# A change to a kernel

A Trainium2 kernel in Tile for eight cores. Each change is traced through the code before it is run; then its result is given, and at the end why.

## The inputs

From the reference program:

~~~python
kernel_name = 'mk_audio_tower_d1_tok_audfeat256_r4_fd2af5'
~~~

The reference program's inputs, by name, type and shape, before any split over the cores:

~~~text
x: bfloat16 [32, 750, 64]
L0_tok_w: bfloat16 [5, 1, 64]
L0_tok_b: bfloat16 [64]
L0_tok_gamma: bfloat16 [64]
L0_tok_beta: bfloat16 [64]
L0_tok_alpha: bfloat16 [64]
L0_attn_f_in_w: bfloat16 [256, 64]
L0_attn_f_conv_w: bfloat16 [128, 4]
L0_attn_f_conv_b: bfloat16 [128]
L0_attn_f_xproj_w: bfloat16 [48, 128]
L0_attn_f_dt_w: bfloat16 [128, 16]
L0_attn_f_dt_b: bfloat16 [128]
L0_attn_f_A_log: bfloat16 [128, 16]
L0_attn_f_D: bfloat16 [128]
L0_attn_f_out_w: bfloat16 [64, 128]
L0_attn_b_in_w: bfloat16 [256, 64]
L0_attn_b_conv_w: bfloat16 [128, 4]
L0_attn_b_conv_b: bfloat16 [128]
L0_attn_b_xproj_w: bfloat16 [48, 128]
L0_attn_b_dt_w: bfloat16 [128, 16]
L0_attn_b_dt_b: bfloat16 [128]
L0_attn_b_A_log: bfloat16 [128, 16]
L0_attn_b_D: bfloat16 [128]
L0_attn_b_out_w: bfloat16 [64, 128]
L0_ffn_gate_w: bfloat16 [64, 8]
L0_ffn_gate_b: bfloat16 [8]
L0_ffn_W1: bfloat16 [8, 64, 128]
L0_ffn_b1: bfloat16 [8, 128]
L0_ffn_W2: bfloat16 [8, 128, 64]
L0_ffn_b2: bfloat16 [8, 64]
~~~

## The kernel

This version passes the check below. Lines that stand in the diff are not repeated here, as marked.

~~~python
# ... lines 1 to 6 stand in the diff
ALU = mybir.AluOpType
PSUM = bass.MemoryType.PSUM
DRAM = bass.MemoryType.DRAM
T = 375
K = 188
TP = 2 * K
R = 192
NB = 4
NG = 4
NS = 16
E = 8
P4 = 94
def input_shard_spec():
    return {"x": (("core_a", "core_b", "hbm"), None, None)}
def kernel(tc, ins, outs):
    nc = tc.nc
    out = outs[0]
    with tc.tile_pool(name="cst", bufs=1) as cst, \
            tc.tile_pool(name="wk", bufs=2) as wk, \
            tc.tile_pool(name="it", bufs=2) as it, \
# ... lines 27 to 140 stand in the diff
                wt[:, j, :, :], self.inw[d][:, 0:1, :].broadcast_to([128, 2, 64]), cwf[:, j:j + 1])
        nc.vector.tensor_copy(wt[:, 4, :, :], self.inw[d][:, 1:2, :].broadcast_to([128, 2, 64]))
        ps = self.gps([128, 5, 128], BF)
        for j in range(5):
            nc.tensor.transpose(ps[:, j, :], flat(wt[:, j, :, :]), self.idb[:])
        wT = cst.tile([128, 5, 128], BF, name="wT" + d)
        nc.vector.tensor_copy(wT[:], ps[:])
        ps2 = self.gps([128, 512], BF)
# ... lines 149 to 181 stand in the diff
            nc.tensor.matmul(pc[:].rearrange("c (q k) -> c q k", q=2), self.dg[:, k, :], rhs,
                             start=(k == 0), stop=(k == 4))
        st = wk.tile([128, 6], F32, name="st")
        nc.vector.bn_stats(st[:], pc[:, 0:T])
        mv = wk.tile([128, 4], F32, name="mv")
        nc.vector.bn_aggr(mv[:, 0:2], st[:])
        nc.vector.tensor_add(mv[:, 0:1], mv[:, 0:1], self.pc[:, 5:6])
        nc.vector.scalar_tensor_tensor(mv[:, 1:2], mv[:, 0:1], mv[:, 0:1], mv[:, 1:2], ALU.mult, ALU.add)
        pm = self.gps([128, 4])
# ... lines 191 to 269 stand in the diff
            src = pd[:].rearrange("c (q k) -> c q k", q=2)
            if not fwd:
                src = src[:, ::-1, :]
            nc.scalar.activation(dl[:, :, b, :], src, ACT.Softplus, bias=w["db"])
        nc.vector.tensor_add(dp[:], dl[:, 0, :, :], dl[:, 1, :, :])
        for b in range(2):
            uv = U[:, b, :].rearrange("c (q k) -> c q k", q=2)
            if not fwd:
                uv = uv[:, ::-1, :]
# ... lines 279 to 313 stand in the diff
        t1 = it.tile([128, NG, 2 * R], BF, name="t1")
        nc.vector.tensor_tensor(flat(t1[:]), flat(af[:, 1]), flat(bt[:, 0]), ALU.mult)
        apf = flat(ap[:])
# ... lines 317 to 324 stand in the diff
                                             0.0, ALU.mult, ALU.add)
            else:
                nc.vector.tensor_tensor_scan(hs[:, o - 1:o - 1 + 2 * R][:, ::-1],
# ... lines 328 to 461 stand in the diff
~~~

## The check

Each version is built for the chip and then run in the instruction-level simulator with its race detector on. The run must end, and the outputs must be finite and agree with the reference within bounds. A version can fail by a data race, a semaphore race, a deadlock, NaN or inf, wrong values, a read of memory that it has not written, or a refusal by the build. The simulator fills memory that was never written with NaN and refuses most reads of bytes that still belong to an earlier tile. Tile gives a tile its slot at its first write; tiles of one tag take their slots in the order in which the code first writes them, while other ready work may be reordered; a deadlock over slots is found when the kernel is built. The race detector takes semaphore waits and drains, with what follows from them, as order. Queue order serves between TensorE's matmuls and transposes, except in the row-tile case below; on another engine it does not order a compute instruction's write after an earlier compute instruction's read, whatever the distance. It also counts as data races, when nothing orders them, two engines on one PSUM bank and 32-partition quadrant, reads included; two matmuls from different row tiles of one tiling mode into one bank and quadrant; and two Pool instructions in which different Q7 cores both read or both write the same 16 partitions, the cores being counted from each operand's start partition. A wait on an engine's compute instruction covers its earlier compute instructions. Most reads of SBUF or PSUM bytes last written under another tensor's name are refused, padding included.

## Change 1, to the kernel above

~~~diff
--- before.py
+++ after.py
@@ -1,6 +1,7 @@
 import concourse.bass as bass
 import concourse.tile as tile
 from concourse import mybir
+from concourse.replica_groups import get_cc_xor_peer_info
 BF = mybir.dt.bfloat16
 F32 = mybir.dt.float32
 ACT = mybir.ActivationFunctionType
@@ -27,114 +28,133 @@
             tc.tile_pool(name="dr", bufs=1, space=DRAM) as dr, \
             tc.tile_pool(name="pg", bufs=3, space=PSUM) as pg, \
             tc.tile_pool(name="pb", bufs=2, space=PSUM) as pb, \
-            tc.tile_pool(name="py", bufs=3, space=PSUM) as py:
-        Kern(nc, tc, ins, out, cst, wk, it, dr, pg, pb, py).run()
+            tc.tile_pool(name="po", bufs=1, space=PSUM) as po, \
+            tc.tile_pool(name="py", bufs=2, space=PSUM) as py:
+        Kern(nc, tc, ins, out, cst, wk, it, dr, pg, pb, po, py).run()
 def flat(ap):
     n = len(ap.shape)
     names = " ".join("abcdefg"[: n - 1])
     return ap.rearrange("p %s -> p (%s)" % (names, names)) if n > 2 else ap
 class Kern:
-    def __init__(self, nc, tc, ins, out, cst, wk, it, dr, pg, pb, py):
+    def __init__(self, nc, tc, ins, out, cst, wk, it, dr, pg, pb, po, py):
         self.__dict__.update(locals())
     def gps(self, shape, dt=F32):
         return self.pg.tile(shape, dt, name="g", tag="g")
+    def exp_table(self):
+        self.nc.scalar.preload_act_table_set("natural_log_exp_and_others")
     def setup(self):
         nc, cst, ins = self.nc, self.cst, self.ins
-        self.xr = cst.tile([125, NB, 6 * 64], BF, name="xr")
-        for h in range(2):
-            nc.sync.dma_start(
-                self.xr[:, 2 * h:2 * h + 2, :],
-                ins["x"][2 * h:2 * h + 2, :, :].rearrange("b (p j) c -> p b (j c)", j=6))
-        self.prow = cst.tile([9, 2, 64], BF, name="prow")
-        for h in range(2):
-            nc.scalar.dma_start(self.prow[0:5, h, :], ins["L0_tok_w"][:, 0, :])
-            for r, nm in enumerate(("b", "gamma", "beta", "alpha")):
-                eng = nc.scalar if r % 2 else nc.gpsimd
-                eng.dma_start(self.prow[5 + r:6 + r, h, :],
-                              ins["L0_tok_" + nm][:].rearrange("(o c) -> o c", o=1))
-        dirs = ("f", "b")
-        self.inw, self.cw, self.al, self.xp, self.dtw, self.ow = {}, {}, {}, {}, {}, {}
-        self.vrow = cst.tile([6, 128], BF, name="vrow")
-        for q, d in enumerate(dirs):
-            pre = "L0_attn_%s_" % d
-            self.inw[d] = cst.tile([128, 2, 64], BF, name="inw" + d)
-            nc.sync.dma_start(self.inw[d][:], ins[pre + "in_w"][:, :].rearrange("(s p) c -> p s c", p=128))
-            self.cw[d] = cst.tile([128, 4], BF, name="cw" + d)
-            nc.sync.dma_start(self.cw[d][:], ins[pre + "conv_w"][:, :])
-            self.xp[d] = cst.tile([48, 128], BF, name="xp" + d)
-            nc.sync.dma_start(self.xp[d][:], ins[pre + "xproj_w"][:, :])
-            self.dtw[d] = cst.tile([128, 16], BF, name="dtw" + d)
-            nc.sync.dma_start(self.dtw[d][:], ins[pre + "dt_w"][:, :])
-            for r, nm in enumerate(("conv_b", "dt_b", "D")):
-                nc.sync.dma_start(self.vrow[3 * q + r:3 * q + r + 1, :],
-                                  ins[pre + nm][:].rearrange("(o c) -> o c", o=1))
-            self.al[d] = cst.tile([128, 16], BF, name="al" + d)
-            nc.sync.dma_start(self.al[d][:], ins[pre + "A_log"][:, :])
-            self.ow[d] = cst.tile([64, 128], BF, name="ow" + d)
-            nc.sync.dma_start(self.ow[d][:], ins[pre + "out_w"][:, :])
-        self.w1 = cst.tile([65, E, 128], BF, name="w1")
-        nc.gpsimd.dma_start(self.w1[0:64, :, :], ins["L0_ffn_W1"][:, :, :].rearrange("e c h -> c e h"))
-        nc.gpsimd.dma_start(self.w1[64:65, :, :], ins["L0_ffn_b1"][:, :].rearrange("(o e) h -> o e h", o=1))
-        self.w2 = cst.tile([128, E, 64], BF, name="w2")
-        nc.gpsimd.dma_start(self.w2[:], ins["L0_ffn_W2"][:, :, :].rearrange("e h c -> h e c"))
-        self.b2 = cst.tile([1, E * 64], BF, name="b2")
-        nc.gpsimd.dma_start(self.b2[:], ins["L0_ffn_b2"][:, :].rearrange("(o e) c -> o (e c)", o=1))
-        self.gw = cst.tile([65, E], BF, name="gw")
-        nc.gpsimd.dma_start(self.gw[0:64, :], ins["L0_ffn_gate_w"][:, :])
-        nc.gpsimd.dma_start(self.gw[64:65, :], ins["L0_ffn_gate_b"][:].rearrange("(o e) -> o e", o=1))
+        V = nc.vector
+        self.xr = [cst.tile([125, 2, 6 * 64], BF, name="xr%d" % i) for i in range(2)]
+        def load_x(eng, i):
+            eng.dma_start(self.xr[i][:],
+                          ins["x"][2 * i:2 * i + 2, :, :].rearrange("b (p j) c -> p b (j c)", j=6))
+        def row(ap):
+            return ap.rearrange("(o c) -> o c", o=1)
+        load_x(nc.sync, 0)
+        self.prow = cst.tile([9, 64], BF, name="prow")
+        nc.scalar.dma_start(self.prow[0:5, :], ins["L0_tok_w"][:, 0, :])
+        for r, nm in enumerate(("b", "gamma", "beta", "alpha")):
+            (nc.scalar if r % 2 else nc.sync).dma_start(self.prow[5 + r:6 + r, :], row(ins["L0_tok_" + nm][:]))
         idf = cst.tile([128, 128], F32, name="idf")
         nc.gpsimd.memset(idf[:], 0.0)
         nc.gpsimd.affine_select(out=idf[:], in_=idf[:], compare_op=ALU.not_equal, fill=1.0, base=0,
                                 pattern=[[-1, 128]], channel_multiplier=1)
         self.idb = cst.tile([128, 128], BF, name="idb")
-        nc.vector.tensor_copy(self.idb[:], idf[:])
+        V.tensor_copy(self.idb[:], idf[:])
+        self.inw, self.cw, self.al, self.xp, self.dtw, self.ow, self.vrow = {}, {}, {}, {}, {}, {}, {}
+        for d in ("f", "b"):
+            pre = "L0_attn_%s_" % d
+            e1, e2 = (nc.sync, nc.gpsimd) if d == "f" else (nc.sync, nc.sync)
+            self.inw[d] = cst.tile([128, 2, 64], BF, name="inw" + d)
+            self.cw[d] = cst.tile([128, 4], BF, name="cw" + d)
+            self.xp[d] = cst.tile([48, 128], BF, name="xp" + d)
+            self.dtw[d] = cst.tile([128, 16], BF, name="dtw" + d)
+            self.vrow[d] = cst.tile([3, 128], BF, name="vrow" + d)
+            self.al[d] = cst.tile([128, 16], BF, name="al" + d)
+            self.ow[d] = cst.tile([64, 128], BF, name="ow" + d)
+            e1.dma_start(self.inw[d][:], ins[pre + "in_w"][:, :].rearrange("(s p) c -> p s c", p=128))
+            e2.dma_start(self.cw[d][:], ins[pre + "conv_w"][:, :])
+            for r, nm in enumerate(("conv_b", "dt_b", "D")):
+                (e1 if r == 1 else e2).dma_start(self.vrow[d][r:r + 1, :], row(ins[pre + nm][:]))
+            e1.dma_start(self.xp[d][:], ins[pre + "xproj_w"][:, :])
+            e2.dma_start(self.dtw[d][:], ins[pre + "dt_w"][:, :])
+            e2.dma_start(self.al[d][:], ins[pre + "A_log"][:, :])
+            e1.dma_start(self.ow[d][:], ins[pre + "out_w"][:, :])
+            if d == "f":
+                load_x(nc.sync, 1)
+        self.w1 = cst.tile([128, E, 128], BF, name="w1")
+        self.gw = cst.tile([128, E], BF, name="gw")
+        for s in range(2):
+            nc.sync.dma_start(self.w1[64 * s:64 * s + 64, :, :], ins["L0_ffn_W1"][:, :, :].rearrange("e c h -> c e h"))
+            nc.sync.dma_start(self.gw[64 * s:64 * s + 64, :], ins["L0_ffn_gate_w"][:, :])
+        self.b1 = cst.tile([1, E, 128], BF, name="b1")
+        nc.sync.dma_start(self.b1[:], ins["L0_ffn_b1"][:, :].rearrange("(o e) h -> o e h", o=1))
+        self.w2 = cst.tile([128, E, 64], BF, name="w2")
+        nc.sync.dma_start(self.w2[:], ins["L0_ffn_W2"][:, :, :].rearrange("e h c -> h e c"))
+        self.b2 = cst.tile([1, E * 64], BF, name="b2")
+        nc.sync.dma_start(self.b2[:], ins["L0_ffn_b2"][:, :].rearrange("(o e) c -> o (e c)", o=1))
+        self.gb = cst.tile([P4, E], BF, name="gb")
+        nc.sync.dma_start(self.gb[:], ins["L0_ffn_gate_b"][:].partition_broadcast(P4))
         self.bof = cst.tile([128, 128], F32, name="bof")
-        nc.vector.memset(self.bof[:], 0.0)
-        nc.vector.memset(self.bof[0:64, 0:64], 1.0 / 64)
-        nc.vector.memset(self.bof[64:128, 64:128], 1.0 / 64)
+        V.memset(self.bof[:], 0.0)
+        V.memset(self.bof[0:64, 0:64], 1.0 / 64)
+        V.memset(self.bof[64:128, 64:128], 1.0 / 64)
         self.bob = cst.tile([128, 128], BF, name="bob")
-        nc.vector.tensor_copy(self.bob[:], self.bof[:])
+        V.tensor_copy(self.bob[:], self.bof[:])
         self.cen = cst.tile([128, 128], BF, name="cen")
-        nc.vector.tensor_sub(self.cen[:], idf[:], self.bof[:])
-        self.ones = cst.tile([16, 128], BF, name="ones")
-        nc.vector.memset(self.ones[:], 1.0)
+        V.tensor_sub(self.cen[:], idf[:], self.bof[:])
+        self.ones = cst.tile([16, TP], BF, name="ones")
+        V.memset(self.ones[:], 1.0)
+        self.zero = cst.tile([1, 512], BF, name="zero")
+        V.memset(self.zero[:], 0.0)
         self.eps3 = cst.tile([128, 1], F32, name="eps3")
-        nc.vector.memset(self.eps3[:], 1e-3)
+        V.memset(self.eps3[:], 1e-3)
         self.eps5 = cst.tile([128, 1], F32, name="eps5")
-        nc.vector.memset(self.eps5[:], 1e-5)
-        nc.scalar.preload_act_table_set("natural_log_exp_and_others")
+        V.memset(self.eps5[:], 1e-5)
+        self.exp_table()
         self.xT = [cst.tile([128, 756], BF, name="xT%d" % i) for i in range(2)]
         self.h = [cst.tile([128, TP], BF, name="h%d" % i) for i in range(2)]
         self.xn = [cst.tile([128, 384], BF, name="xn%d" % i) for i in range(2)]
         for i in range(2):
-            nc.vector.memset(self.xT[i][:, 0:1], 0.0)
-            nc.vector.memset(self.xT[i][:, 751:756], 0.0)
-            nc.vector.memset(self.h[i][:, T:TP], 0.0)
-            nc.vector.memset(self.xn[i][:], 0.0)
-        self.dtu = [cst.tile([128, 2, 2, R], BF, name="dtu%d" % i) for i in range(4)]
-        self.apair = [cst.tile([128, NG, 2, R], F32, name="apair%d" % i) for i in range(2)]
-        self.afl = [cst.tile([128, 2, NG, 2, R], BF, name="afl%d" % i) for i in range(2)]
-        self.hs = [cst.tile([128, NG * 2 * R + 4], BF, name="hs%d" % i) for i in range(2)]
-        self.stg = [cst.tile([16, 2, 2, 2, R], BF, name="stg%d" % i) for i in range(2)]
-        for t in self.dtu + self.apair + self.afl + self.hs + self.stg:
-            nc.gpsimd.memset(t[:], 0.0)
-        pp = self.gps([128, 16], BF)
-        nc.tensor.transpose(pp[:, 0:9], flat(self.prow[:]), self.idb[0:9, 0:9])
+            V.memset(self.xT[i][:, 0:1], 0.0)
+            V.memset(self.xT[i][:, 751:756], 0.0)
+            V.memset(self.h[i][:, T:TP], 0.0)
+            V.memset(self.xn[i][:, 0:3], 0.0)
+            V.memset(self.xn[i][:, 3 + TP:], 0.0)
+        pp = self.gps([128, 16])
+        prow2 = cst.tile([9, 2, 64], BF, name="prow2")
+        V.tensor_copy(prow2[:], self.prow[:].rearrange("r (o c) -> r o c", o=1).broadcast_to([9, 2, 64]))
+        nc.tensor.matmul(pp[:, 0:9], flat(prow2[:]), self.idb[0:9, 0:9], start=True, stop=True)
         self.pc = cst.tile([128, 9], F32, name="pc")
-        nc.vector.tensor_copy(self.pc[:], pp[:, 0:9])
-        self.oma = cst.tile([128, 1], F32, name="oma")
-        nc.vector.tensor_scalar(self.oma[:], self.pc[:, 8:9], -1.0, 1.0, ALU.mult, ALU.add)
-        pv = self.gps([128, 16], BF)
-        nc.tensor.transpose(pv[:, 0:6], self.vrow[:], self.idb[0:6, 0:6])
-        self.vc = cst.tile([128, 6], F32, name="vc")
-        nc.vector.tensor_copy(self.vc[:], pv[:, 0:6])
+        V.tensor_copy(self.pc[:], pp[:, 0:9])
         self.dg = cst.tile([128, 5, 128], BF, name="dg")
         for k in range(5):
-            nc.vector.tensor_scalar_mul(self.dg[:, k, :], self.idb[:], self.pc[:, k:k + 1])
-    def weights(self, q, d):
+            V.tensor_scalar_mul(self.dg[:, k, :], self.idb[:], self.pc[:, k:k + 1])
+        self.oma = cst.tile([128, 1], F32, name="oma")
+        V.tensor_scalar(self.oma[:], self.pc[:, 8:9], -1.0, 1.0, ALU.mult, ALU.add)
+    def buffers(self):
+        cst, G = self.cst, self.nc.gpsimd
+        self.dtu = [cst.tile([128, 2, 2, R], BF, name="dtu%d" % i) for i in range(4)]
+        self.stg = [cst.tile([16, 2, 2, 2, R], BF, name="stg%d" % i) for i in range(2)]
+        self.apair = [cst.tile([128, NG, 2, R], F32, name="apair%d" % i) for i in range(3)]
+        self.afl = [cst.tile([128, 2, NG, 2, R], BF, name="afl%d" % i) for i in range(3)]
+        self.hs = [cst.tile([128, NG * 2 * R + 4], BF, name="hs%d" % i) for i in range(2)]
+        for t in self.stg:
+            self.nc.vector.memset(t[:], 0.0)
+        for t in self.dtu + self.apair + self.afl:
+            G.memset(t[:][..., 0:2], 0.0)
+            G.memset(t[:][..., 2 + K:], 0.0)
+        for t in self.hs:
+            G.memset(t[:, 0:4], 0.0)
+            G.memset(t[:, NG * 2 * R:], 0.0)
+    def weights(self, d):
         nc, cst = self.nc, self.cst
         cwf = cst.tile([128, 4], F32, name="cwf" + d)
         nc.vector.tensor_copy(cwf[:], self.cw[d][:])
+        A = cst.tile([128, 16], F32, name="A" + d)
+        nc.scalar.activation(A[:], self.al[d][:], ACT.Exp)
+        nc.vector.tensor_scalar_mul(A[:], A[:], -1.0)
         wt = cst.tile([128, 5, 2, 64], BF, name="wt" + d)
         for j in range(4):
             nc.vector.tensor_scalar_mul(
@@ -149,33 +169,42 @@
         nc.tensor.transpose(ps2[:, 0:48], self.xp[d][:], self.idb[0:48, 0:48])
         nc.tensor.transpose(ps2[0:16, 128:256], self.dtw[d][:], self.idb[:])
         nc.tensor.transpose(ps2[:, 256:320], self.ow[d][:], self.idb[0:64, 0:64])
+        nc.tensor.transpose(ps2[:, 384:387], self.vrow[d][:], self.idb[0:3, 0:3])
+        vc = cst.tile([128, 3], F32, name="vc" + d)
+        nc.vector.tensor_copy(vc[:], ps2[:, 384:387])
         xpT = cst.tile([128, 48], BF, name="xpT" + d)
         nc.vector.tensor_copy(xpT[:], ps2[:, 0:48])
         dtT = cst.tile([16, 128], BF, name="dtT" + d)
         nc.vector.tensor_copy(dtT[:], ps2[0:16, 128:256])
         owT = cst.tile([128, 64], BF, name="owT" + d)
         nc.vector.tensor_scalar_mul(owT[:], ps2[:, 256:320], 0.5)
-        ps3 = self.gps([128, 128])
-        nc.tensor.matmul(ps3[:], self.xp[d][0:16, :], dtT[:], start=True, stop=True)
+        ps3 = self.gps([128, 192])
+        nc.tensor.matmul(ps3[:, 0:128], self.xp[d][0:16, :], dtT[:], start=True, stop=True)
+        nc.tensor.matmul(ps3[:, 128:192], self.ow[d][:], self.cen[0:64, 0:64], start=True, stop=True)
         wd = cst.tile([128, 128], BF, name="wd" + d)
-        nc.vector.tensor_copy(wd[:], ps3[:])
-        A = cst.tile([128, 16], F32, name="A" + d)
-        nc.scalar.activation(A[:], self.al[d][:], ACT.Exp)
-        nc.vector.tensor_scalar_mul(A[:], A[:], -1.0)
+        nc.vector.tensor_copy(wd[:], ps3[:, 0:128])
+        cow = cst.tile([128, 3, 64], BF, name="cow" + d)
+        nc.vector.memset(cow[:], 0.0)
+        nc.vector.tensor_scalar_mul(cow[:, 1, :], ps3[:, 128:192], 0.5)
         dd = cst.tile([128, 128], BF, name="dd" + d)
-        nc.vector.tensor_scalar_mul(dd[:], self.idb[:], self.vc[:, 3 * q + 2:3 * q + 3])
-        return dict(wT=wT, xpT=xpT, owT=owT, wd=wd, A=A, dd=dd,
-                    cb=self.vc[:, 3 * q:3 * q + 1], db=self.vc[:, 3 * q + 1:3 * q + 2])
+        nc.vector.tensor_scalar_mul(dd[:], self.idb[:], vc[:, 2:3])
+        return dict(wT=wT, xpT=xpT, owT=owT, wd=wd, A=A, dd=dd, cow=flat(cow[:]), cb=vc[:, 0:1], db=vc[:, 1:2])
     def front(self, bp):
         nc, wk = self.nc, self.wk
         xT, h, xn = self.xT[bp], self.h[bp], self.xn[bp]
-        xrv = self.xr[:, 2 * bp:2 * bp + 2, :].rearrange("p b (j c) -> p j b c", j=6)
-        ps = self.gps([128, 6, 128], BF)
+        xrv = self.xr[bp][:].rearrange("p b (j c) -> p j b c", j=6)
+        xTv = xT[:, 1:751].rearrange("c (p j) -> c j p", j=6)
         blk = wk.tile([125, 6, 2, 64], BF, name="blk", bufs=1)
-        nc.gpsimd.tensor_copy(blk[:], xrv)
-        for j in range(6):
-            nc.tensor.transpose(ps[:, j, 0:125], flat(blk[:, j, :, :]), self.idb[0:125, 0:125])
-        nc.vector.tensor_copy(xT[:, 1:751].rearrange("c (p j) -> c j p", j=6), ps[:, :, 0:125])
+        nc.vector.tensor_copy(blk[:], xrv)
+        for g in range(2):
+            ps = self.gps([128, 3, 128])
+            for j in range(3):
+                nc.tensor.matmul(ps[:, j, 0:125], flat(blk[:, 3 * g + j, :, :]), self.idb[0:125, 0:125],
+                                 start=True, stop=True)
+            if g == 0:
+                nc.vector.tensor_copy(xTv[:, 0:3, :], ps[:, :, 0:125])
+            else:
+                nc.scalar.activation(xTv[:, 3:6, :], ps[:, :, 0:125], ACT.Copy)
         pc = self.gps([128, TP])
         for k in range(5):
             rhs = xT[:, k:k + 752].rearrange("c (k q two) -> c q k two", q=2, two=2)[:, :, :, 0]
@@ -191,79 +220,76 @@
         nc.tensor.matmul(pm[:, 0:2], self.bof[:], mv[:, 0:2], start=True, stop=True)
         gm = wk.tile([128, 10], F32, name="gm")
         nc.vector.tensor_copy(gm[:, 0:2], pm[:, 0:2])
-        nc.vector.tensor_mul(gm[:, 2:3], gm[:, 0:1], gm[:, 0:1])
-        nc.vector.tensor_sub(gm[:, 3:4], gm[:, 1:2], gm[:, 2:3])
-        nc.scalar.activation(gm[:, 4:5], gm[:, 3:4], ACT.Ln, bias=self.eps3[:])
+        nc.vector.scalar_tensor_tensor(gm[:, 3:4], gm[:, 0:1], gm[:, 0:1], gm[:, 1:2], ALU.mult, ALU.subtract)
+        nc.scalar.activation(gm[:, 4:5], gm[:, 3:4], ACT.Ln, bias=self.eps3[:], scale=-1.0)
         nc.scalar.activation(gm[:, 5:6], gm[:, 4:5], ACT.Exp, scale=-0.5)
+        nc.vector.tensor_sub(gm[:, 2:3], self.pc[:, 5:6], gm[:, 0:1])
         nc.vector.tensor_mul(gm[:, 6:7], gm[:, 5:6], self.pc[:, 6:7])
-        nc.vector.tensor_sub(gm[:, 7:8], self.pc[:, 5:6], gm[:, 0:1])
-        nc.vector.scalar_tensor_tensor(gm[:, 7:8], gm[:, 7:8], gm[:, 6:7], self.pc[:, 7:8], ALU.mult, ALU.add)
-        rl = wk.tile([128, TP], F32, name="rl", bufs=1)
+        nc.vector.scalar_tensor_tensor(gm[:, 7:8], gm[:, 2:3], gm[:, 6:7], self.pc[:, 7:8], ALU.mult, ALU.add)
+        rl = wk.tile([128, TP], F32, name="rl", tag="rl", bufs=1)
         nc.scalar.activation(rl[:, 0:T], pc[:, 0:T], ACT.Relu, bias=gm[:, 7:8], scale=gm[:, 6:7])
         nc.vector.tensor_scalar_mul(gm[:, 8:10], gm[:, 6:8], self.pc[:, 8:9])
-        a1 = wk.tile([128, TP], F32, name="a1", bufs=1)
+        a1 = wk.tile([128, TP], F32, name="a1", tag="a1", bufs=1)
         nc.vector.tensor_scalar(a1[:, 0:T], pc[:, 0:T], gm[:, 8:9], gm[:, 9:10], ALU.mult, ALU.add)
         nc.vector.scalar_tensor_tensor(h[:, 0:T], rl[:, 0:T], self.oma[:], a1[:, 0:T], ALU.mult, ALU.add)
         ph = self.gps([128, TP])
         nc.tensor.matmul(ph[:], self.cen[:], h[:], start=True, stop=True)
-        sq = wk.tile([128, TP], BF, name="sq")
+        rs = self.rstd(ph)
+        nc.vector.tensor_mul(xn[:, 3:3 + TP].rearrange("c (k q) -> c q k", q=2),
+                             ph[:].rearrange("c (q k) -> c q k", q=2),
+                             rs[:].rearrange("c (q k) -> c q k", q=2))
+    def rstd(self, ph):
+        nc, wk = self.nc, self.wk
+        sq = wk.tile([128, TP], BF, name="sq", bufs=1)
         nc.scalar.activation(sq[:], ph[:], ACT.Square)
         pq = self.gps([128, TP])
         nc.tensor.matmul(pq[:], self.bob[:], sq[:], start=True, stop=True)
-        lv = wk.tile([128, TP], F32, name="lv")
+        lv = wk.tile([128, TP], F32, name="lv", tag="rl", bufs=1)
         nc.scalar.activation(lv[:], pq[:], ACT.Ln, bias=self.eps5[:])
-        rs = wk.tile([128, TP], F32, name="rs")
+        rs = wk.tile([128, TP], F32, name="rs", tag="a1", bufs=1)
         nc.scalar.activation(rs[:], lv[:], ACT.Exp, scale=-0.5)
-        nc.vector.tensor_mul(xn[:, 3:3 + TP].rearrange("c (k q) -> c q k", q=2),
-                             ph[:].rearrange("c (q k) -> c q k", q=2),
-                             rs[:].rearrange("c (q k) -> c q k", q=2))
-    def proj(self, u):
-        nc, wk = self.nc, self.wk
-        bp, d, w = u["bp"], u["d"], u["w"]
-        xn = self.xn[bp]
-        U = wk.tile([128, 2, TP], BF, name="U")
-        Z = wk.tile([128, 2, TP], BF, name="Z", bufs=3)
-        dl = wk.tile([128, 2, 2, K], F32, name="dl")
-        dp = wk.tile([128, 2, K], F32, name="dp")
-        u.update(U=U, Z=Z, dl=dl, dp=dp, dtu=self.dtu[u["u"]])
-        def mov(b, off):
-            v = xn[64 * b:64 * b + 64, off:off + TP]
-            return v.rearrange("c (k q) -> c q k", q=2)
+        return rs
+    def mov(self, u, b, off):
+        v = self.xn[u["bp"]][64 * b:64 * b + 64, off:off + TP]
+        return v.rearrange("c (k q) -> c q k", q=2)
+    def proj_u(self, u):
+        nc, w = self.nc, u["w"]
+        U = u["U"] = self.cst.tile([128, 2, TP], BF, name="U%d" % u["u"])
         for b in range(2):
             hb = slice(64 * b, 64 * b + 64)
             pu = self.gps([128, 2, K])
             for j in range(4):
-                off = j if d == "f" else 6 - j
-                nc.tensor.matmul(pu[:], w["wT"][hb, j, :], mov(b, off), start=(j == 0), stop=(j == 3))
+                off = j if u["fwd"] else 6 - j
+                nc.tensor.matmul(pu[:], w["wT"][hb, j, :], self.mov(u, b, off), start=(j == 0), stop=(j == 3))
             nc.scalar.activation(U[:, b, :], flat(pu[:]), ACT.Silu, bias=w["cb"])
+    def proj_z(self, u):
+        nc, w = self.nc, u["w"]
+        Z = u["Z"] = self.cst.tile([128, 2, TP], BF, name="Z%d" % u["u"])
         for b in range(2):
             hb = slice(64 * b, 64 * b + 64)
             pz = self.gps([128, 2, K])
-            nc.tensor.matmul(pz[:], w["wT"][hb, 4, :], mov(b, 3), start=True, stop=True)
+            nc.tensor.matmul(pz[:], w["wT"][hb, 4, :], self.mov(u, b, 3), start=True, stop=True)
             nc.scalar.activation(Z[:, b, :], flat(pz[:]), ACT.Silu)
     def gates(self, u):
-        nc, wk = self.nc, self.wk
-        w, U, dl, dp, dtu = u["w"], u["U"], u["dl"], u["dp"], u["dtu"]
-        fwd = u["d"] == "f"
+        nc, cst = self.nc, self.cst
+        w, U, fwd = u["w"], u["U"], u["fwd"]
+        dl = u["dl"] = cst.tile([128, 2, 2, K], F32, name="dl%d" % u["u"])
+        dp = u["dp"] = cst.tile([128, 2, K], F32, name="dp%d" % u["u"])
+        dtu = u["dtu"] = self.dtu[u["u"]]
         first = 0 if fwd else 1
         stg = self.stg[u["u"] % 2]
-        sc = self.dr.tile([NS // NG, 2, 2, NG, 2 * R], BF, name="sc%d" % u["u"])
-        u.update(sc=sc, first=first)
-        for b in range(2):
-            pB = self.gps([16, 2, K])
-            nc.tensor.matmul(flat(pB[:]), w["xpT"][:, 16:32], U[:, b, :], start=True, stop=True)
-            pC = self.gps([16, 2, K])
-            nc.tensor.matmul(flat(pC[:]), w["xpT"][:, 32:48], U[:, b, :], start=True, stop=True)
-            for s in range(2):
-                par = first if s == 0 else 1 - first
-                nc.vector.tensor_copy(stg[:, 0, s, b, 2:2 + K], pB[:, par, :])
-                o = 2 if s == 0 else (3 if fwd else 1)
-                nc.vector.tensor_copy(stg[:, 1, s, b, o:o + K], pC[:, par, :])
-        for g in range(NS // NG):
-            nc.sync.dma_start(sc[g].rearrange("x s n f -> n x s f"),
-                              stg[4 * g:4 * g + 4, :, :, :, :].rearrange("n x s b r -> n x s (b r)"))
-        u["CB"] = wk.tile([16, 2, K], BF, name="CB")
-        nc.vector.tensor_mul(u["CB"][:], stg[:, 0, 0, :, 2:2 + K], stg[:, 1, 0, :, 2:2 + K])
+        sc = u["sc"] = self.dr.tile([NS // NG, 2, 2, NG, 2 * R], BF, name="sc%d" % u["u"])
+        for x in range(2):
+            for b in range(2):
+                p = self.gps([16, 2, K])
+                nc.tensor.matmul(flat(p[:]), w["xpT"][:, 16 + 16 * x:32 + 16 * x], U[:, b, :], start=True, stop=True)
+                for s in range(2):
+                    par = first if s == 0 else 1 - first
+                    o = 2 if s == 0 or x == 0 else (3 if fwd else 1)
+                    nc.vector.tensor_copy(stg[:, x, s, b, o:o + K], p[:, par, :])
+            for g in range(NS // NG):
+                nc.sync.dma_start(sc[g, x].rearrange("s n f -> n s f"),
+                                  stg[4 * g:4 * g + 4, x, :, :, :].rearrange("n s b r -> n s (b r)"))
         for b in range(2):
             pd = self.gps([128, TP])
             nc.tensor.matmul(pd[:], w["wd"][:], U[:, b, :], start=True, stop=True)
@@ -279,35 +305,45 @@
             nc.vector.tensor_mul(dtu[:, :, b, 2:2 + K], dl[:, :, b, :], uv)
         if not fwd:
             nc.vector.memset(dtu[:, 0, :, 2 + K - 1:2 + K], 0.0)
+        u["CB"] = cst.tile([16, 2, K], BF, name="CB%d" % u["u"])
+        nc.vector.tensor_mul(u["CB"][:], stg[:, 0, 0, :, 2:2 + K], stg[:, 1, 0, :, 2:2 + K])
+    def open_unit(self, u):
+        nc, w, U = self.nc, u["w"], u["U"]
         u["y"] = []
         for b in range(2):
             y = self.py.tile([128, 2, K], F32, name="y", tag="y")
             uv = U[:, b, :].rearrange("c (q k) -> c q k", q=2)
-            if not fwd:
+            if not u["fwd"]:
                 uv = uv[:, ::-1, :]
             nc.tensor.matmul(y[:], w["dd"][:], uv, start=True, stop=False)
             pcb = self.gps([128, K])
-            nc.tensor.matmul(pcb[:], self.ones[:], u["CB"][:, b, :], start=True, stop=True)
-            cd = wk.tile([128, K], BF, name="cd")
-            nc.vector.tensor_mul(cd[:], pcb[:], dtu[:, 0, b, 2:2 + K])
+            nc.tensor.matmul(pcb[:], self.ones[:, 0:128], u["CB"][:, b, :], start=True, stop=True)
+            cd = self.wk.tile([128, K], BF, name="cd")
+            nc.vector.tensor_mul(cd[:], pcb[:], u["dtu"][:, 0, b, 2:2 + K])
             nc.tensor.matmul(y[:, 0, :], self.idb[:], cd[:], start=False, stop=False)
             u["y"].append(y)
-    def item(self, u, g, k):
+    def item_exps(self, k):
+        nc = self.nc
+        u, g = self.us[k // 4], k % 4
+        ap, af, A = self.apair[k % 3], self.afl[k % 3], u["w"]["A"]
+        for n in range(NG):
+            s = A[:, NG * g + n:NG * g + n + 1]
+            nc.scalar.activation(af[:, :, n, :, 2:2 + K], u["dl"][:], ACT.Exp, scale=s)
+            nc.scalar.activation(ap[:, n, :, 2:2 + K], u["dp"][:], ACT.Exp, scale=s)
+    def item(self, k):
         nc, it = self.nc, self.it
-        fwd = u["d"] == "f"
-        ap, af, hs = self.apair[k % 2], self.afl[k % 2], self.hs[k % 2]
-        A, dl, dp, dtu = u["w"]["A"], u["dl"], u["dp"], u["dtu"]
+        u, g = self.us[k // 4], k % 4
+        fwd = u["fwd"]
+        ap, af, hs = self.apair[k % 3], self.afl[k % 3], self.hs[k % 2]
+        dtu = u["dtu"]
         Bt = it.tile([128, 2, NG, 2 * R], BF, name="Bt")
         Ct = it.tile([128, 2, NG, 2 * R], BF, name="Ct")
         nc.sync.dma_start(flat(Bt[:]), u["sc"][g, 0].rearrange("s n f -> (s n f)").partition_broadcast(128))
         nc.sync.dma_start(flat(Ct[:]), u["sc"][g, 1].rearrange("s n f -> (s n f)").partition_broadcast(128))
-        for n in range(NG):
-            s = A[:, NG * g + n:NG * g + n + 1]
-            nc.scalar.activation(ap[:, n, :, 2:2 + K], dp[:], ACT.Exp, scale=s)
-            nc.scalar.activation(af[:, :, n, :, 2:2 + K].rearrange("p s b k -> p (s b) k") if False
-                                 else af[:, :, n, :, 2:2 + K], dl[:], ACT.Exp, scale=s)
+        if g == 0:
+            self.open_unit(u)
         bt = it.tile([128, 2, NG, 2 * R], BF, name="bt")
-        eng = nc.vector if k < 2 else nc.gpsimd
+        eng = nc.vector if k == 0 else nc.gpsimd
         dv = dtu[:].rearrange("p s b r -> p s (b r)")
         for s in range(2):
             eng.tensor_tensor(bt[:, s], dv[:, s:s + 1, :].broadcast_to([128, NG, 2 * R]), Bt[:, s], ALU.mult)
@@ -317,8 +353,8 @@
         order = range(NG) if fwd else range(NG - 1, -1, -1)
         for n in order:
             pbt = self.pb.tile([128, 2 * R], F32, name="pbt", tag="pbt")
-            nc.tensor.matmul(pbt[:], self.idb[:], t1[:, n, :], start=True, stop=False)
-            nc.tensor.matmul(pbt[:], self.idb[:], bt[:, 1, n, :], start=False, stop=True)
+            nc.tensor.matmul(pbt[:], self.idb[:], bt[:, 1, n, :], start=True, stop=False)
+            nc.tensor.matmul(pbt[:], self.idb[:], t1[:, n, :], start=False, stop=True)
             o = 2 + n * 2 * R
             if fwd:
                 nc.vector.tensor_tensor_scan(hs[:, o + 1:o + 1 + 2 * R], apf[:, n * 2 * R:(n + 1) * 2 * R], pbt[:],
@@ -328,134 +364,170 @@
                                              apf[:, n * 2 * R:(n + 1) * 2 * R][:, ::-1], pbt[:, ::-1],
                                              0.0, ALU.mult, ALU.add)
         hv = hs[:, 2:2 + NG * 2 * R]
-        q = it.tile([128, NG * 2 * R], BF, name="q")
+        q = it.tile([128, NG * 2 * R], BF, name="q", bufs=1)
         nc.vector.tensor_tensor(q[:], flat(af[:, 0]), hv, ALU.mult)
         pr = it.tile([128, 2, NG, 2, R], BF, name="pr")
+        nc.vector.tensor_tensor(flat(pr[:, 1]), hv, flat(Ct[:, 1]), ALU.mult)
         nc.vector.tensor_tensor(flat(pr[:, 0]), q[:], flat(Ct[:, 0]), ALU.mult)
-        nc.vector.tensor_tensor(flat(pr[:, 1]), hv, flat(Ct[:, 1]), ALU.mult)
         o1 = 3 if fwd else 1
         last = g == NS // NG - 1
         for b in range(2):
             for n in range(NG):
-                stop = last and n == NG - 1
-                nc.tensor.matmul(u["y"][b][:, 0, :], self.idb[:], pr[:, 0, n, b, 2:2 + K], start=False, stop=False)
-                nc.tensor.matmul(u["y"][b][:, 1, :], self.idb[:], pr[:, 1, n, b, o1:o1 + K], start=False, stop=stop)
-    def finish_unit(self, u):
-        nc = self.nc
-        u["yz"] = []
-        fwd = u["d"] == "f"
-        for b in range(2):
-            yz = self.cst.tile([128, 2, K], BF, name="yz%d_%d" % (u["u"], b))
-            yv = u["y"][b][:] if fwd else u["y"][b][:, ::-1, :]
-            nc.vector.tensor_mul(yz[:], yv, u["Z"][:, b, :].rearrange("c (q k) -> c q k", q=2))
-            u["yz"].append(yz)
-    def ffn(self, uf, ub, b):
-        nc, wk = self.nc, self.wk
-        bp = uf["bp"]
-        h = self.h[bp]
+                nc.tensor.matmul(u["y"][b][:, 1, :], self.idb[:], pr[:, 1, n, b, o1:o1 + K], start=False, stop=False)
+            for n in range(NG):
+                nc.tensor.matmul(u["y"][b][:, 0, :], self.idb[:], pr[:, 0, n, b, 2:2 + K],
+                                 start=False, stop=last and n == NG - 1)
+        if last:
+            u["yz"] = []
+            for b in range(2):
+                yz = u["Z"][:, b, :].rearrange("c (q k) -> c q k", q=2)
+                yv = u["y"][b][:] if fwd else u["y"][b][:, ::-1, :]
+                nc.vector.tensor_mul(yz, yv, yz)
+                u["yz"].append(u["Z"][:, b, :])
+    @staticmethod
+    def tok(ap, i):
+        o = (i % 2) * K + i // 2
+        return ap[:, o:o + 2 * P4 - 1:2]
+    def ffn_norm(self, bp):
+        nc, wk, tok = self.nc, self.wk, self.tok
+        us, h = self.us[2 * bp:2 * bp + 2], self.h[bp]
+        ph = self.gps([128, TP])
+        nc.tensor.matmul(ph[:], self.cen[:], h[:], start=True, stop=False)
+        for n, u in enumerate(us):
+            for b in range(2):
+                cow = u["w"]["cow"]
+                nc.tensor.matmul(ph[:], cow[:, 64:192] if b == 0 else cow[:, 0:128], u["yz"][b],
+                                 start=False, stop=(n == 1 and b == 1))
+        rs = self.rstd(ph)
+        x2 = self.x2 = wk.tile([128, TP], BF, name="x2", bufs=1)
+        nc.vector.tensor_mul(x2[:], ph[:], rs[:])
+        G8 = [P4, 8, E]
+        pl = self.gps(G8)
+        for b in range(2):
+            hb = slice(64 * b, 64 * b + 64)
+            for i in range(4):
+                nc.tensor.matmul(pl[:, 4 * b + i, :], tok(x2[hb, :], i), self.gw[hb, :], start=True, stop=True)
+        lg = wk.tile(G8, F32, name="lg", bufs=1)
+        nc.vector.tensor_tensor(lg[:], pl[:], self.gb[:].rearrange("p (o e) -> p o e", o=1).broadcast_to(G8), ALU.add)
+        m8 = wk.tile(G8, F32, name="m8", bufs=1)
+        for i in range(8):
+            nc.vector.max(m8[:, i, :], lg[:, i, :])
+        lc = wk.tile(G8, F32, name="lc", bufs=1)
+        nc.vector.tensor_sub(lc[:], lg[:], m8[:, :, 0:1].broadcast_to(G8))
+        ex = wk.tile(G8, F32, name="ex", bufs=1)
+        nc.scalar.activation(ex[:], lc[:], ACT.Exp)
+        sm = wk.tile([P4, 16], F32, name="sm", bufs=1)
+        nc.vector.reduce_sum(sm[:, 0:8], ex[:], axis=mybir.AxisListType.X)
+        nc.vector.reciprocal(sm[:, 8:16], sm[:, 0:8])
+        mk = wk.tile(G8, F32, name="mk", bufs=1)
+        nc.vector.tensor_tensor(mk[:], lg[:], m8[:, :, 1:2].broadcast_to(G8), ALU.is_ge)
+        nc.vector.tensor_mul(mk[:], mk[:], ex[:])
+        cw = self.cwt = wk.tile(G8, F32, name="cwt", bufs=1)
+        nc.vector.tensor_mul(cw[:], mk[:], sm[:, 8:16].rearrange("p (i o) -> p i o", o=1).broadcast_to(G8))
+        po = self.pot = self.po.tile([P4, 2, 4, 64], F32, name="po", tag="po")
+        nc.tensor.matmul(po[:].rearrange("p b i c -> p (b i c)"), self.ones[0:1, 0:P4], self.zero[:], start=True, stop=False)
+        for b in range(2):
+            hb = slice(64 * b, 64 * b + 64)
+            for i in range(4):
+                nc.tensor.matmul(po[:, b, i, :], tok(h[hb, :], i), self.idb[hb, hb], start=False, stop=False)
+                for u in us:
+                    nc.tensor.matmul(po[:, b, i, :], tok(u["yz"][b], i), u["w"]["owT"][:],
+                                     start=False, stop=False)
+    def ffn_experts(self, bp, b):
+        nc, wk, tok = self.nc, self.wk, self.tok
         hb = slice(64 * b, 64 * b + 64)
-        def tok(ap, i):
-            o = (i % 2) * K + i // 2
-            return ap[:, o:o + 2 * P4 - 1:2]
-        po = self.gps([P4, 4, 64])
-        for i in range(4):
-            nc.tensor.matmul(po[:, i, :], tok(flat(uf["yz"][b][:]), i), uf["w"]["owT"][:], start=True, stop=False)
-            nc.tensor.matmul(po[:, i, :], tok(flat(ub["yz"][b][:]), i), ub["w"]["owT"][:], start=False, stop=False)
-            nc.tensor.matmul(po[:, i, :], tok(h[hb, :], i), self.idb[hb, hb], start=False, stop=True)
-        res = wk.tile([P4, 4, 64], F32, name="res")
-        nc.vector.tensor_copy(res[:], po[:])
-        st = wk.tile([P4, 4, 6], F32, name="st2")
-        mv = wk.tile([P4, 4, 2], F32, name="mv2")
-        for i in range(4):
-            nc.vector.bn_stats(st[:, i, :], res[:, i, :])
-            nc.vector.bn_aggr(mv[:, i, :], st[:, i, :])
-        rs = wk.tile([P4, 8], F32, name="rs2")
-        nc.vector.tensor_scalar_add(rs[:, 0:4], mv[:, :, 1], 1e-5)
-        nc.gpsimd.tensor_tensor(rs[:, 4:8], rs[:, 0:4], self.mhalf[0:P4, :], ALU.pow)
-        x2 = wk.tile([P4, 4, 64], BF, name="x2")
-        for i in range(4):
-            nc.vector.tensor_scalar(x2[:, i, :], res[:, i, :], mv[:, i, 0:1], rs[:, 4 + i:5 + i],
-                                    ALU.subtract, ALU.mult)
-        pt = self.gps([64, 4, 96], BF)
-        for i in range(4):
-            nc.tensor.transpose(pt[:, i, 0:P4], x2[:, i, :], self.idb[0:P4, 0:P4])
-        xt = wk.tile([65, 4, P4], BF, name="xt2")
-        nc.vector.memset(xt[64:65, :, :], 1.0)
-        nc.vector.tensor_copy(xt[0:64, :, :], pt[:, :, 0:P4])
-        pl = self.gps([P4, 4, E])
-        for i in range(4):
-            nc.tensor.matmul(pl[:, i, :], xt[:, i, :], self.gw[:], start=True, stop=True)
-        lg = wk.tile([P4, 4, E], F32, name="lg")
-        nc.vector.tensor_copy(lg[:], pl[:])
-        m8 = wk.tile([P4, 4, E], F32, name="m8")
-        for i in range(4):
-            nc.vector.max(m8[:, i, :], lg[:, i, :])
-        lc = wk.tile([P4, 4, E], F32, name="lc")
-        nc.vector.tensor_sub(lc[:], lg[:], m8[:, :, 0:1].broadcast_to([P4, 4, E]))
-        ex = wk.tile([P4, 4, E], F32, name="ex")
-        nc.scalar.activation(ex[:], lc[:], ACT.Exp)
-        sm = wk.tile([P4, 8], F32, name="sm")
-        nc.vector.reduce_sum(sm[:, 0:4], ex[:], axis=mybir.AxisListType.X)
-        nc.vector.reciprocal(sm[:, 4:8], sm[:, 0:4])
-        mk = wk.tile([P4, 4, E], F32, name="mk")
-        nc.vector.tensor_tensor(mk[:], lg[:], m8[:, :, 1:2].broadcast_to([P4, 4, E]), ALU.is_ge)
-        nc.vector.tensor_mul(mk[:], mk[:], ex[:])
-        cw = wk.tile([P4, 4, E], F32, name="cw2")
-        nc.vector.tensor_mul(cw[:], mk[:], sm[:, 4:8].rearrange("p (i o) -> p i o", o=1).broadcast_to([P4, 4, E]))
         gs = []
         for e in range(E):
-            p1 = self.gps([128, 4 * P4])
-            nc.tensor.matmul(p1[:], self.w1[:, e, :], flat(xt[:]), start=True, stop=True)
-            ge = wk.tile([128, 4, P4], BF, name="ge%d" % e, bufs=1)
-            nc.scalar.activation(flat(ge[:]), p1[:], ACT.Gelu)
+            p1 = self.gps([128, TP])
+            nc.tensor.matmul(p1[:], self.b1[:, e, :], self.ones[0:1, :], start=True, stop=False)
+            nc.tensor.matmul(p1[:], self.w1[hb, e, :], self.x2[hb, :], start=False, stop=True)
+            ge = wk.tile([128, TP], BF, name="ge%d" % e, bufs=1)
+            nc.scalar.activation(ge[:], p1[:], ACT.Gelu)
             gs.append(ge)
-        fin = self.fin[:, 2 * bp + b, :].rearrange("p (i c) -> p i c", i=4)
+        po, fin = self.pot, self.fin
         for i in range(4):
             p2 = self.gps([P4, E, 64])
             nc.tensor.matmul(flat(p2[:]), self.ones[0:1, 0:P4], self.b2[:], start=True, stop=False)
             for e in range(E):
-                nc.tensor.matmul(p2[:, e, :], gs[e][:, i, :], self.w2[:, e, :], start=False, stop=(e == E - 1))
-            wy = wk.tile([P4, E, 64], F32, name="wy")
-            nc.vector.tensor_mul(wy[:], p2[:], cw[:, i, :].rearrange("p (e o) -> p e o", o=1).broadcast_to([P4, E, 64]))
-            s4 = wk.tile([P4, 64], F32, name="s4")
-            nc.vector.reduce_sum(s4[:], wy[:].rearrange("p e c -> p c e"), axis=mybir.AxisListType.X)
-            nc.vector.tensor_add(fin[:, i, :], s4[:], res[:, i, :])
+                nc.tensor.matmul(p2[:, e, :], tok(gs[e], i), self.w2[:, e, :], start=False, stop=(e == E - 1))
+            wy = wk.tile([P4, E, 64], BF, name="wy")
+            cw = self.cwt[:, 4 * b + i, :].rearrange("p (e o) -> p e o", o=1).broadcast_to([P4, E, 64])
+            nc.vector.tensor_mul(wy[:], p2[:], cw)
+            for e in range(E):
+                nc.tensor.matmul(po[:, b, i, :], self.idb[0:P4, 0:P4], wy[:, e, :], start=False,
+                                 stop=(b == 1 and i == 3 and e == E - 1))
+        nc.vector.tensor_copy(fin[:, 2 * bp + b, :], po[:, b, :, :].rearrange("p i c -> p (i c)"))
+    def send(self, cc, sem, bp):
+        nc, tc = self.nc, self.tc
+        mine = self.fin[:, 2 * bp:2 * bp + 2, :]
+        every = self.every[bp]
+        def store(src, lo, n):
+            for b in range(2):
+                o = self.out.rearrange("(r s) t c -> s r t c", s=4)[2 * bp + b, lo:lo + n]
+                nc.sync.dma_start(o[:, 0:372, :].rearrange("r (p i) c -> p r (i c)", i=4), src[0:93, :, b, :])
+                nc.sync.dma_start(o[:, 372:375, :].rearrange("r (p i) c -> p r (i c)", i=3), src[93:94, :, b, 0:192])
+        for arm in tc.SwitchCoreId([mybir.EngineType.Pool, mybir.EngineType.SP]):
+            rank, node = arm.logical % 8, arm.node_id_4
+            if rank == 0:
+                inc = 0
+                for r in range(1, 8):
+                    inc += bin(get_cc_xor_peer_info(arm.logical + r, r, node_id_4=node).peer_dma_mask).count("1")
+                if bp == 0:
+                    cc.wait_entry_barrier(synchronizes=[every[:]])
+                store(mine.rearrange("p (r b) f -> p r b f", r=1), 0, 1)
+                cc.wait_inc(sem, inc, acquire=[every[:]])
+                store(every[:], 1, 7)
+            else:
+                peer = get_cc_xor_peer_info(arm.logical, rank, node_id_4=node)
+                cc.remote_dma(every[:, rank - 1], mine, remote_sem=sem, pid=peer.peer_pid,
+                              routing_id=peer.peer_routing_id, dma_engine_mask=peer.peer_dma_mask)
     def run(self):
-        nc, tc = self.nc, self.tc
-        self.setup()
-        self.mhalf = self.cst.tile([128, 4], F32, name="mhalf")
-        nc.vector.memset(self.mhalf[:], -0.5)
-        self.fin = self.cst.tile([P4, NB, 256], BF, name="fin")
-        self.every = self.cst.tile([P4, 8, NB * 256], BF, name="every")
-        W = {}
-        for q, d in enumerate(("f", "b")):
-            W[d] = self.weights(q, d)
-        self.front(0)
-        self.front(1)
-        us = []
-        for bp in range(2):
-            for d in ("f", "b"):
-                us.append(dict(u=len(us), bp=bp, d=d, w=W[d]))
-        k = 0
-        for bp in range(2):
-            pair = us[2 * bp:2 * bp + 2]
-            for u in pair:
-                self.proj(u)
-            for u in pair:
-                self.gates(u)
-                for g in range(NS // NG):
-                    self.item(u, g, k)
-                    k += 1
-                self.finish_unit(u)
-            for b in range(2):
-                self.ffn(pair[0], pair[1], b)
-        fin = self.fin[:].rearrange("p b f -> p (b f)")
-        with tc.collective(replica_groups=[list(range(8))], shared_outs=[self.every[:]], sems=1) as cc:
-            cc.remote_dma_broadcast_einops(self.every[:], fin, remote_sem=cc.sems[0], repeat="R p f -> S p R f")
-            cc.wait_inc(cc.sems[0], 16, acquire=[self.every[:]])
-        for r in range(8):
-            for b in range(NB):
-                src = self.every[:, r, b * 256:(b + 1) * 256]
-                o = self.out[NB * r + b, :, :]
-                nc.sync.dma_start(o[0:372, :].rearrange("(p i) c -> p (i c)", i=4), src[0:93, :])
-                nc.sync.dma_start(o[372:375, :].rearrange("(p i) c -> p (i c)", i=3), src[93:94, 0:192])
+        nc, tc, cst = self.nc, self.tc, self.cst
+        with tc.manual_schedule(engines={mybir.EngineType.Activation}):
+            self.setup()
+            self.fin = cst.tile([P4, NB, 256], BF, name="fin")
+            self.every = [cst.tile([P4, 7, 2, 256], BF, name="every%d" % i) for i in range(2)]
+            W = {"f": self.weights("f")}
+            self.front(0)
+            self.buffers()
+            self.us = [dict(u=2 * bp + q, bp=bp, fwd=(q == 0), d="fb"[q]) for bp in range(2) for q in range(2)]
+            us = self.us
+            us[0]["w"] = us[2]["w"] = W["f"]
+            self.proj_u(us[0])
+            self.gates(us[0])
+            self.exp_table()
+            self.item_exps(0)
+            W["b"] = self.weights("b")
+            us[1]["w"] = us[3]["w"] = W["b"]
+            self.item_exps(1)
+            for k in range(16):
+                if k + 2 < 16:
+                    self.item_exps(k + 2)
+                if k == 0:
+                    self.front(1)
+                if k == 1:
+                    self.proj_u(us[1])
+                    self.proj_z(us[0])
+                    self.proj_z(us[1])
+                    self.gates(us[1])
+                    self.exp_table()
+                if k == 5:
+                    for u in us[2:]:
+                        self.proj_u(u)
+                        self.proj_z(u)
+                    for u in us[2:]:
+                        self.gates(u)
+                    self.exp_table()
+                if k == 8:
+                    self.ffn_norm(0)
+                if k == 9:
+                    self.ffn_experts(0, 0)
+                    self.ffn_experts(0, 1)
+                    self.exp_table()
+                self.item(k)
+            self.ffn_norm(1)
+            self.ffn_experts(1, 0)
+            self.ffn_experts(1, 1)
+        with tc.collective(replica_groups=[list(range(8))], shared_outs=[e[:] for e in self.every], sems=2) as cc:
+            for bp in range(2):
+                self.send(cc, cc.sems[bp], bp)
~~~

### Trace

1. The diff, hunk by hunk.
   - Import, pools: `po` (1 bank) is added and `py` drops from 3 to 2. `exp_table` is new.
   - Setup: DMA queues are changed, `xr`, `prow` and `vrow` are split, `w1` and `gw` are duplicated on partitions 0-63 and 64-127, and `b1`, `gb`, `zero` are new.
   - `buffers`: three `apair`/`afl`, with only the pads cleared.
   - `weights`: a `vrow` transpose joins `ps2`, and `cow` is built from `ps3[:, 128:192]`.
   - `front`: fp32 matmul transposes; `rstd` is shared, with tags `rl` and `a1`.
   - `proj` is split; U, Z, dl, dp and CB go to `cst`. `gates` stores per `x`. `open_unit` is split from `gates` and `item_exps` from `item`.
   - `item`: matmul order changed, and yz is written over Z.
   - The FFN becomes `ffn_norm` (`ph`, `pl`, `po`) and `ffn_experts`, both halves sharing `pl` and `po`.
   - `send` and `run`: ACT in manual order, per-rank remote DMA, two semaphores.

2. PSUM: 3 + 2 + 1 + 2 = 8 banks of 2 KiB. `po` is 2·4·64 = 512 fp32, one bank; `y` is 376 fp32, one bank; `ps` [128,3,128] is 384 fp32. All fit.

3. SBUF in bytes per partition, rounded up to 32.
   - Inputs and constants: 3968 (xr, prow, idf, idb) + 2240 (weights of both directions) + 6208 (w1, gw, b1, w2, b2, gb) + 2880 + 6144 (xT, h, xn) + 1632 + 8128 (`weights` results) = 31200.
   - `buffers`: 6144 + 6144 + 18432 + 18432 + 6208 = 55360.
   - U, Z, dl, dp, CB: 33152. fin and every: 16384. So `cst` is 136096.
   - `it`: 12288·4 + 6144 + 3072 = 58368.
   - `wk`: about 16896, with ge 6144, wy 2048 and blk 1536 the largest.
   - Total 211360 against 224 KiB − 16 KiB, about 208 KiB. It fits by about 1,500 bytes on these figures; what the collective reserves is not printed.

4. Dictionary order in `run`. `item_exps(k + 2)` needs `u["dl"]`. At k=1, `item_exps(3)` uses unit 0, then `gates(us[1])` runs; k=2 calls `item_exps(4)` on unit 1. At k=5, `item_exps(7)` is still unit 1 and gates of units 2 and 3 follow; k=6 calls `item_exps(8)` on unit 2. The last is `item_exps(15)` at k=13. All keys exist.

5. Does ACT in code order stall on the three-deep buffers? `item_exps(3)` at k=1 writes `apair[0]`, last read by `item(0)`, emitted earlier. At k=13, `item_exps(15)` writes index 0, last read by `item(12)`. Every wait points backwards in code, so no cycle appears there.

6. `y` with two slots: `item(3)` reads both y tiles into Z before `item(4)` opens unit 1. The first matmul of each y has `start=True` over all 376 columns, and the rest are `start=False`. The reordered `pr` matmuls only add, so sums hold.

7. Unwritten bytes. `apair`, `afl` and `dtu` have columns 0:2 and 190:192 cleared, and 2:190 are written by exps or gates. The forward scan covers hs 3..1538, with 0..3 cleared. The backward scan writes 1..1536, and `hv` ends at 1537, inside the cleared 1536..1539. `xn` has 0:3 and 379: cleared, and the farthest read is 6+376 = 382. These close.

8. Tags `rl` and `a1` with one slot: in `front`, `rl` and `a1` are both consumed by the write of `h`, before `lv` and `rs` are first written. That order is the code's own, so it closes.

9. `po` in `ffn_norm`. The zero matmul has `start=True` over 512 columns, so every later add lands on set bits. The h matmuls use `h[hb, :]`: partitions 0-63 for b=0, 64-127 for b=1. Are they two row tiles into one bank with nothing between? After `tok(h[hb, :], 3)` of b=0 come `for u in us:` two matmuls with `u["yz"]`, contraction 128, into the same tile. Those span the full array, so queue order holds from the 64-row tile to them and from them to the next tile. The last b=0 access is therefore ordered before the first b=1 access. In `ffn_experts` the `wy` matmuls contract 94 rows from partition 0, which is not a second 64-row tile. No race follows here.

10. `p1`: the bias matmul contracts one row at partition 0, then `self.w1[hb, e, :]` contracts 64 rows. These differ in tiling mode, not two row tiles of one mode. Each e has its own `p1` tile.

11. `pl` in `ffn_norm`. `pl = self.gps(G8)` is [94, 8, 8] fp32, 256 bytes, one bank, partitions 0-93. The loop issues `nc.tensor.matmul(pl[:, 4 * b + i, :], tok(x2[hb, :], i), self.gw[hb, :], start=True, stop=True)`.
   - b=0, i=0..3: stationary x2[0:64], rows 0-63, columns 0..31 of pl.
   - b=1, i=0..3: rows 64-127, columns 32..63 of the same bank, output partitions 0-93, thus quadrants 0, 1 and 2.
   - Both halves contract 64 rows and give 94 outputs, so the tiling mode is the same and the row tiles are 0 and 64.

12. Does something order i=3 of b=0 before i=0 of b=1? No matmul stands between them in the code. Both need the same `x2` write and `gw` DMAs made long before; such waits name DVE and DMA, not the earlier matmul. The Trainium skill's PSUM page says that different row tiles may not access one bank at the same time and that software must synchronize them. That pages's completion order for matmuls does not cancel this: issuing in order does not keep the two tiles' writes apart. Tile leaves two TensorE writes to queue order, and the check says queue order does not serve across row tiles.

13. Correction to a possible escape: at k=8 the scheduler could slip a full-array matmul of `item(7)` between the halves. In `ffn_norm(1)`, after the loop, no earlier item work remains once x2 exists, since x2 depends on the last yz; only later work could intervene. The earlier version avoided the case: its logits contracted `xt[:, i, :]` with 65 rows from partition 0, for one b per tile.

14. `send`: core 0 counts bits of each peer's mask into `inc`, and the peers write distinct `every[:, rank - 1]` slices, each pass with its own semaphore. The mask helper and the output ownership are not printed; nothing printed shows a fault ahead of step 11.

15. Weighing: space and ordering elsewhere close. The `pl` halves are two matmuls of one tiling mode, row tiles 0 and 64, in one bank and shared quadrants, with nothing ordering them. The forecast is a data race reported during the FFN, before the collective.

Verdict before the run: it fails with a data race (chance of passing: 10 in 100).

### Result

The version failed with a data race.

~~~text
concourse.bass_interp.WorkerRaceCondition: Worker process crashed during simulation: 1 (exit code 1), 2 (exit code 1), 3 (exit code 1), 4 (exit code 1), 5 (exit code 1), 6 (exit code 1), 7 (exit code 1), 8 (exit code 1)
Worker 1 raised bass_rust.PsumBankConflict: PSUM bank conflict (core 0): PE WRITE(po_1231) and the earlier PE WRITE(po_1231) both use PSUM bank 5, partitions 0-31, and nothing orders them: the earlier instruction is PE instruction #666 and engine PE is only synchronized with PE instructions through #634. PSUM collision: two Tensor Engine matmuls from different row tiles (stationary operands at SBUF partitions 0 and 64, tiling mode 64x128) write the same PSUM bank quadrant (partitions 0-93 and 0-93) without ordering. The PE array runs different row tiles of one tiling mode concurrently; on trn2 [cut]
Prior Instruction I-1242 :  PE Matmult out=[dt.float32@po_1231_set+192:[[512, 94], [1, 64]]] in=[dt.bfloat16@idb_133_set:[[128, 64], [1, 64]], dt.bfloat16@h0_201_set+189:[[376, 64], [2, 94]]] start_tensor_calc=False stop_tensor_calc=False tile_size=(64, 128) tile_position=(0, 0) ldweights=False  layer=timed_kernel
Current Instruction I-1245 :  PE Matmult out=[dt.float32@po_1231_set+256:[[512, 94], [1, 64]]] in=[dt.bfloat16@idb_133_set+8256:[[128, 64], [1, 64]], dt.bfloat16@h0_201_set+24064:[[376, 64], [2, 94]]] start_tensor_calc=False stop_tensor_calc=False tile_size=(64, 128) tile_position=(64, 0) ldweights=False  update:S[PE_88]+=12 layer=timed_kernel
Prior Instruction Traceback:
File "kernel.py", line 33, in kernel
Kern(nc, tc, ins, out, cst, wk, it, dr, pg, pb, po, py).run()
File "kernel.py", line 522, in run
self.ffn_norm(0)
File "kernel.py", line 432, in ffn_norm
nc.tensor.matmul(po[:, b, i, :], tok(h[hb, :], i), self.idb[hb, hb], start=False, stop=Fals
~~~

## Trying a fix

The message sets I-1242, `po` offset 192 (b=0, i=3), row tile (0, 0), against I-1245, offset 256 (b=1, i=0), row tile (64, 0). Both have tile size 64x128 and write bank 5, partitions 0-93. Step 9 took the two `u["yz"]` matmuls between them as order; they are only queue order, and PE is synchronized through #634, short of #666. The tail of the message is cut. The change's `h[hb, :]` line writing both halves into one `po` sets it off. The `pl` line of step 11 has the same slip. A repair can give the second row tile a bank of its own, supply a wait or an explicit drain, or remove that row tile. Contracting all 128 partitions against a selector removes it without another bank: `self.idb[:, hb]` selects the half for `po`, and a zero-padded `gw` does so for `pl`.

~~~diff
--- before.py
+++ after.py
@@ -85,8 +85,9 @@
                 load_x(nc.sync, 1)
         self.w1 = cst.tile([128, E, 128], BF, name="w1")
-        self.gw = cst.tile([128, E], BF, name="gw")
+        self.gw = cst.tile([128, 2, E], BF, name="gw")
+        V.memset(self.gw[:], 0.0)
         for s in range(2):
             nc.sync.dma_start(self.w1[64 * s:64 * s + 64, :, :], ins["L0_ffn_W1"][:, :, :].rearrange("e c h -> c e h"))
-            nc.sync.dma_start(self.gw[64 * s:64 * s + 64, :], ins["L0_ffn_gate_w"][:, :])
+            nc.sync.dma_start(self.gw[64 * s:64 * s + 64, s, :], ins["L0_ffn_gate_w"][:, :])
         self.b1 = cst.tile([1, E, 128], BF, name="b1")
         nc.sync.dma_start(self.b1[:], ins["L0_ffn_b1"][:, :].rearrange("(o e) h -> o e h", o=1))
@@ -407,5 +408,5 @@
             hb = slice(64 * b, 64 * b + 64)
             for i in range(4):
-                nc.tensor.matmul(pl[:, 4 * b + i, :], tok(x2[hb, :], i), self.gw[hb, :], start=True, stop=True)
+                nc.tensor.matmul(pl[:, 4 * b + i, :], tok(x2[:], i), self.gw[:, b, :], start=True, stop=True)
         lg = wk.tile(G8, F32, name="lg", bufs=1)
         nc.vector.tensor_tensor(lg[:], pl[:], self.gb[:].rearrange("p (o e) -> p o e", o=1).broadcast_to(G8), ALU.add)
@@ -430,5 +431,5 @@
             hb = slice(64 * b, 64 * b + 64)
             for i in range(4):
-                nc.tensor.matmul(po[:, b, i, :], tok(h[hb, :], i), self.idb[hb, hb], start=False, stop=False)
+                nc.tensor.matmul(po[:, b, i, :], tok(h[:], i), self.idb[:, hb], start=False, stop=False)
                 for u in us:
                     nc.tensor.matmul(po[:, b, i, :], tok(u["yz"][b], i), u["w"]["owT"][:],
~~~

Both groups now use the full array, so neither bank sees two row tiles. The added products are finite values times zero, so the sums keep their meaning. `gw` grows from 16 to 32 bytes per partition, within its 32-byte padding, and Tile orders its memset before the two DMAs. The remaining risk is a fault that the first one hid, most likely in `send`, whose entry barrier names only `every[0]`, or in the values of the rewritten FFN. Chance of passing: 77 in 100.

The patched version stopped with an error in the simulator.

~~~text
concourse.bass_interp.WorkerFailure: Worker process crashed during simulation: 1 (exit code 1), 2 (exit code 1), 3 (exit code 1), 4 (exit code 1), 5 (exit code 1), 6 (exit code 1), 7 (exit code 1), 8 (exit code 1)
Worker 1 raised RuntimeError: Attempt to read from psum tensor po_1232 but that data is in the middle of an accumulation group.
(The other workers' errors are in this exception's `raised`, and on stderr.)
~~~

### A second try, on top of the first

The row-tile collision is no longer reported; another fault that it hid now shows. The message names a read of `po_1232` inside an accumulation group. The zero matmul in `ffn_norm` opens one group over all 512 columns, and only `stop=(b == 1 and i == 3 and e == E - 1)` closes it. Yet `ffn_experts(0, 0)` ends with `nc.vector.tensor_copy(fin[:, 2 * bp + b, :], po[:, b, :, :]...)` after the b=0 sums, so that copy reads before any matmul has carried `stop`. The change put both halves into one `po` and kept one copy per half. One repair is to read only after the closing matmul: one copy of both halves once b is 1. A stop per half would instead add into a group already closed. The earlier version read whole `y` tiles after a stop on one parity's columns, so a closing matmul over 64 columns likely suffices.

~~~diff
--- before.py
+++ after.py
@@ -458,5 +458,6 @@
                 nc.tensor.matmul(po[:, b, i, :], self.idb[0:P4, 0:P4], wy[:, e, :], start=False,
                                  stop=(b == 1 and i == 3 and e == E - 1))
-        nc.vector.tensor_copy(fin[:, 2 * bp + b, :], po[:, b, :, :].rearrange("p i c -> p (i c)"))
+        if b == 1:
+            nc.vector.tensor_copy(fin[:, 2 * bp:2 * bp + 2, :], po[:].rearrange("p b i c -> p b (i c)"))
     def send(self, cc, sem, bp):
         nc, tc = self.nc, self.tc
~~~

The only read of `po` now follows its last matmul, and the copy moves the same 2 by 256 values per partition into the same two rows of `fin`. `ffn_norm(1)` still waits for that read before it reuses the slot, so no cycle is added and no space changes. What remains is untried code behind it: the second batch pair's FFN, and `send` with its entry barrier on `every[0]` alone and its counts per rank. Chance of passing: 76 in 100.

The patched version passed the check.

The run confirms that nothing printed behind the two faults fails, `send` included; the patched version was not run on a chip. The patch cures both: one row tile per bank, and the read after the closing `stop`. The second half of it answers the simulator's rule on open groups; by the Trainium skill's PSUM page a chip needs no such change for a synchronised read. It gives up the b=0 copy's place before the b=1 expert matmuls. A `po` tile per b, filled in `ffn_experts`, was another possible repair. No run tested the `pl` hunk alone, nor the remark on a stop per half.

## Why change 1 failed

The case turns on one rule: matmuls from different row tiles of one tiling mode may not write one bank and quadrant unless a wait or an explicit drain orders them. It stands in the message, the check and the Trainium skill's PSUM page. Full-array matmuls issued in between are neither.

The first kernel's FFN also used `h[hb, :]`, but with one b per PSUM tile.

The second fault has its own rule, and the simulator sets it: in this kernel, the group opened over the whole bank may be read only after its closing matmul. The first kernel closed each `po` tile's groups before it copied them. The PSUM page says that a chip allows a synchronised read of a partial sum in the middle of a group, and that `last_mm` has no observable effect there.

On a chip the PSUM page measured error 1004 for such row-tile writes at four or more columns. It has no case with full-array matmuls between (not run).

The trace in hindsight. The forecast was right, but through another pair: steps 11 and 12 decided on `pl`, while the message names `po`. The mechanism is the same.

Step 9 is false: "queue order holds from the 64-row tile to them and from them to the next tile". Its "No race follows here" and step 15's "space and ordering elsewhere close" fall with it.

The escape that step 13 grants at k=8 is false too. By the message a full-array matmul between the halves would order nothing. Nor could `item(7)` supply one there: `x2` depends on unit 1's `u["yz"]`, which needs all of `item(7)`'s matmuls first.

The `pl` pair is likely a second race, not named by the message. `po` needs no `x2`, so Tile likely issued it first. The patched version lacks both pairs.

The trace also missed the copy of the b=0 half while the group in `po` was still open, which the second run showed.

The SBUF, PSUM and index sums recount correctly. Step 14 rested on an unprinted mask helper; the last run showed no fault there.

To carry over. When a change lets matmuls from different row tiles of one tiling mode, such as the two 64-row halves here, write one PSUM bank and quadrant, look for a wait or an explicit drain between them; under this check full-array matmuls issued between them do not order them. Then look for a read of the first half before the shared group's closing matmul, which the simulator refuses.
